# A change to a kernel

A Trainium2 kernel in raw Bass. Each change is traced through the code before it is run; then its result is given, and at the end why.

## The inputs

The reference program's inputs, by name, type and shape:

~~~text
L0_attn_a_x: float32 [2, 1024, 128]
L0_attn_a_Wq: float32 [128, 128]
L0_attn_a_Wk: float32 [128, 128]
L0_attn_a_Wv: float32 [128, 128]
L0_attn_a_Wo: float32 [128, 128]
L0_attn_b_fwd_a_logit: float32 [128]
L0_attn_b_fwd_Wx: float32 [128, 128]
L0_attn_b_fwd_bx: float32 [128]
L0_attn_b_fwd_Wgx: float32 [128, 128]
L0_attn_b_fwd_bgx: float32 [128]
L0_attn_b_fwd_Wga: float32 [128, 128]
L0_attn_b_fwd_bga: float32 [128]
L0_attn_b_fwd_Wo: float32 [128, 128]
L0_attn_b_fwd_bo: float32 [128]
L0_attn_b_bwd_a_logit: float32 [128]
L0_attn_b_bwd_Wx: float32 [128, 128]
L0_attn_b_bwd_bx: float32 [128]
L0_attn_b_bwd_Wgx: float32 [128, 128]
L0_attn_b_bwd_bgx: float32 [128]
L0_attn_b_bwd_Wga: float32 [128, 128]
L0_attn_b_bwd_bga: float32 [128]
L0_attn_b_bwd_Wo: float32 [128, 128]
L0_attn_b_bwd_bo: float32 [128]
L0_attn_b_ld_W: float32 [128, 128]
L0_attn_b_ld_b: float32 [128]
L0_ffn_weight: float32 [128, 128]
L0_ffn_alpha: float32 [1]
L0_ffn_bias: float32 [128]
L1_attn_a_Wq: float32 [128, 128]
L1_attn_a_Wk: float32 [128, 128]
L1_attn_a_Wv: float32 [128, 128]
L1_attn_a_Wo: float32 [128, 128]
L1_attn_a_bo: float32 [128]
L1_attn_b_W_query: float32 [16, 128, 8]
L1_attn_b_W_key: float32 [16, 128, 8]
L1_attn_b_W_val: float32 [16, 128, 8]
L1_attn_b_W_out: float32 [16, 8, 128]
L1_ffn_Wg: float32 [128, 8]
L1_ffn_We: float32 [128, 128]
L1_ffn_be: float32 [128]
~~~

## The kernel

This version passes the check below. Parts that the changes do not touch are left out, as marked.

~~~python
from contextlib import ExitStack
import numpy as np
import concourse.bass as bass
from concourse import mybir
ALU = mybir.AluOpType
ACT = mybir.ActivationFunctionType
AX = mybir.AxisListType
F32 = mybir.dt.float32
BF16 = mybir.dt.bfloat16
F16 = mybir.dt.float16
P = 128
B, S = 2, 1024
N = B * S
NC = N // 512
NT = N // P
H, D = 16, 8
# ... lines 17 to 19 left out
HALF = 16
QT = P - 1 - 2 * HALF
WT = -(-S // QT)
QW = WT * QT
KW = WT * P
PADW = HALF + QW + HALF + 3
# ... lines 26 to 40 left out
AHEAD_W = 5
# ... lines 42 to 45 left out
B_NAMES = ["f_a", "f_bx", "f_bgx", "f_bga", "f_bo", "b_a", "b_bx", "b_bgx", "b_bga", "b_bo", "ld_b",
           "ffn_b", "bo", "be", "alpha"]
WI = {n: i for i, n in enumerate(W_NAMES)}
BI = {n: i for i, n in enumerate(B_NAMES)}
def build(nc, xT, weights, biases, wg, out, stages=8):
    with ExitStack() as ctx:
        def sb(name, shape, dt=F32):
            return ctx.enter_context(nc.sbuf_tensor(name, shape, dt))
        def sem(name):
            return ctx.enter_context(nc.semaphore(name))
# ... lines 56 to 63 left out
        bank = [ctx.enter_context(nc.psum_tensor(f"bank{i}", [P, 512], F32)) for i in range(2)]
        wide = ctx.enter_context(nc.psum_tensor("wide", [P, 6, 512], F32))
        def bk(i):
            return wide[:, i, :] if i < 6 else bank[i - 6][:, :]
# ... lines 68 to 70 left out
        xp = sb("xp", [P, B, PADW])
        W = sb("W", [P, len(W_NAMES), P])
        bias = sb("bias", [P, len(B_NAMES)])
# ... lines 74 to 76 left out
        ones = sb("ones", [P, P])
        meanw = sb("meanw", [P, P])
# ... lines 79 to 91 left out
        bmean = sb("bmean", [P, 1])
        tern = sb("tern", [P, P])
        tg = sb("tg", [P, 2, P])
        ts_ = sb("ts_", [P, 4])
        eas = sb("eas", [P, 4])
        big = sb("big", [P, 7 * N])
        V = sb("V", [P, B * WT, H, D + 1])
        aT = sq
        xwin = xcsq[:, 0:B * KW].rearrange("p (b t k) -> p b t k", b=B, t=WT)
        scr = sb("scr", [P, B * KW + 3 * (KW + QW) // 2 + 1])
# ... lines 102 to 104 left out
        partq = partw[:, 3 * KW:3 * (KW + QW)].rearrange("p (n c) -> p n c", n=3)
        ptw = scr[:, 0:4 * QW].rearrange("p (n c) -> p n c", n=4)
        ow = scr[:, 4 * QW:4 * QW + 4 * OW].rearrange("p (n c) -> p n c", n=4)
# ... lines 108 to 116 left out
        KQs = sb("KQs", [P, PAIRS * B * QW], BF16)
# ... lines 118 to 122 left out
        nmw = sb("nmw", [P, 4, WT])
# ... lines 124 to 130 left out
        s0 = big[0:H, o:o + B * WT * P].rearrange("p (b t k) -> p b t k", b=B, t=WT)
        s0s = sb("s0s", [H, B, 4])
        s0t = sb("s0t", [P, B, WT, H])
        o0 = sb("o0", [H, B, H, D + 1])
        o0s = sb("o0s", [H, B, D + 1])
        z0 = sb("z0", [H, B, H, D])
# ... lines 137 to 155 left out
        tw = sem("tw")
        tw_sum = sem("tw_sum")
        ea_ready = sem("ea_ready")
        x_new = sem("x_new")
        ln_mean, ln_cent, ln_sq, ln_var = sem("ln_mean"), sem("ln_cent"), sem("ln_sq"), sem("ln_var")
        ln_std, ln_rstd = sem("ln_std"), sem("ln_rstd")
        ln_b, xn_ready = sem("ln_b"), sem("xn_ready")
# ... lines 163 to 169 stand in the diff
        partw_out = [sem(f"partw_out{i}") for i in range(2)]
        q0_max = sem("q0_max")
        opw_in = [sem(f"opw_in{i}") for i in range(16)]
        wx_ready, wx_read = sem("wx_ready"), sem("wx_read")
        ws_ready, ws_exp = sem("ws_ready"), sem("ws_exp")
        wv_done = sem("wv_done")
# ... lines 176 to 186 left out
        pv_done, pv_evac = sem("pv_done"), sem("pv_evac")
# ... lines 188 to 191 left out
        g0 = sem("g0")
        g0v = sem("g0v")
# ... lines 194 to 203 left out
        def bcol(name):
            return bias[:, BI[name]:BI[name] + 1]
# ... lines 206 to 209 left out
        def xn(c):
            b, o = c // 2, HALF + 512 * (c % 2)
            return xp[:, b, o:o + 512]
        def xnt(t):
            b, o = t // KT, HALF + P * (t % KT)
            return xp[:, b, o:o + P]
        QCH = ((0, 5), (5, 5), (10, 1))
        def chunks():
            for b in range(B):
                for t, n in QCH:
                    yield "q", b, xp[:, b, HALF + t * QT:HALF + (t + n) * QT], n * QT, t * QT
                for t, n in WG:
                    yield "k", b, xwin[:, b, t:t + n, :], n * P, t * P
                for t, n in WG:
                    yield "v", b, None, n * P, b * WT + t
# ... lines 225 to 286 left out
        def _(sp):
# ... lines 288 to 291 left out
            sp.dma_start(bias[:, :], biases).then_inc(w_loaded, 16)
# ... lines 293 to 301 left out
            def windowed_attention():
# ... lines 303 to 310 left out
                def load_group(g):
                    b, p0 = g // 4, g % 4 * 2
                    for odd in range(2):
# ... lines 314 to 316 left out
                        sp.dma_start(qopw[r:r + KR, p0:p0 + 2, QW * b:QW * b + QW],
                                     qw_dram[:, h, QW * b:QW * b + QW]).then_inc(opw_in[2 * g + odd], 16)
# ... lines 319 to 324 left out
                def heads_out(u):
                    b, p, r, h = place_w(u)
                    sp.wait_ge(pv_evac, u + 1)
                    sp.dma_start(ow_dram[b, h, :, :].rearrange("r (c q) -> c r q", c=4),
                                 ow[:, u % 4, :]).then_inc(o_out[u % 4], 16)
                def batch_in(b):
                    for j in range(4):
                        sp.wait_ge(o_out[j], 16 * H * (b + 1) // 4)
                    sp.dma_start(denw[:, b, :], ow_dram[b, :, D, 0:S].rearrange("h (g q) -> h g q", g=8)).then_inc(w_den, 16)
                    sp.dma_start(aT[:, S * b:S * b + S], ow_dram[b, :, 0:D, 0:S]).then_inc(w_in, 16)
# ... lines 335 to 375 left out
            def full_attentions():
# ... lines 377 to 381 left out
                def shift(i):
# ... lines 383 to 385 left out
                    at, o = S * b + 512 * y, 8 * (i % 2)
# ... lines 387 to 392 left out
                def heads_out(i):
                    s = UNITS + i
                    sp.wait_ge(pv_evac, s + 1)
                    sp.dma_start(o_dram[i // H, i % H, :, :, :].rearrange("r c q -> c r q"), of[:, s % 4, :]).then_inc(o_out[s % 4], 16)
                def block_in(blk):
                    for j in range(4):
                        sp.wait_ge(o_out[j], 16 * (UNITS + H * (blk + 1)) // 4)
                    sp.dma_start(denf[:, blk % 4, :], o_dram[blk, :, D, :, :].rearrange("h c q -> c h q")).then_inc(o_den, 16)
                    at = 512 * (blk % 4)
                    sp.dma_start(aT[:, at:at + 512], o_dram[blk, :, 0:D, :, :].rearrange("h r c q -> h r (c q)")).then_inc(o_in[blk % 4], 16)
# ... lines 403 to 412 left out
                def result_out(r):
                    for j in range(2):
                        sp.wait_ge(c_x, 2 * r + j + 1)
                        at = S * (r % 2) + 512 * j
                        sp.dma_start(out[:, at:at + 512], x[:, at:at + 512]).then_inc(stored, 16)
# ... lines 418 to 455 left out
        def _(pool):
# ... lines 457 to 521 left out
            def add_means(t):
                pool.wait_ge(mt_evac, t + 1)
                pool.tensor_tensor(mrow[:, :], mrow[:, :], mtmp[:, :], ALU.add).then_inc(mt_add, 1)
# ... lines 525 to 530 left out
            def chain(r, name):
# ... lines 532 to 537 left out
                if name == "add":
                    pool.wait_ge(mx_read, m_index[r, "gate"] + 1)
                    for j in range(2):
                        c = 2 * b + j
                        pool.tensor_tensor(xch(x, c), xch(x, c), xch(xc, c), ALU.add).then_inc(c_x, 1)
# ... lines 543 to 561 left out
        def _(pe):
            def mm(o, l, r, start=True, stop=True, **kw):
                return nc.tensor.matmul(o, l, r, start=start, stop=stop, **kw)
            def track(c, i, chunk):
                for g in range(4):
                    ins = mm(bk(TRACK)[32 * g:32 * g + 32, P * c:P * c + P], wmean[:, i:i + 1].broadcast_to((P, 32)),
# ... lines 568 to 570 left out
            def layernorm(k, tracked, after=None):
                def mean(c):
# ... lines 573 to 578 left out
                    for g in range(4):
                        ins = mm(bk(TRACK)[32 * g:32 * g + 32, P * c:P * c + P], meanw[:, 0:32],
# ... lines 581 to 583 left out
                    mm(bk(MEAN[c % 2]), meanw[:, :], xch(x, c)).then_inc(ln_mean, 1)
                def variance(c):
# ... lines 586 to 588 left out
                    for g in range(4):
                        ins = mm(bk(4 + c % 2)[32 * g:32 * g + 32, 0:P], meanw[:, 0:32], xch(sq, c)[:, P * g:P * g + P])
                    ins.then_inc(ln_var, 1)
                def spread(c):
# ... lines 593 to 595 left out
                    else:
                        pe.wait_ge(xn_ready, NC * k + c)
# ... lines 598 to 613 left out
                    after(0)
                spread(3)
                if after:
                    for c in range(1, NC):
# ... lines 618 to 628 stand in the diff
                    if n >= CBUF:
                        was, count = free[n - CBUF]
                        if was == "v":
# ... lines 632 to 637 stand in the diff
                            ins = mm(bk(n % CBUF)[:, (t - at) * P:(t - at + 1) * P], xwin[:, t // WT, t % WT, :], wn)
                        free.append(("v", n - m + 1))
                    else:
                        ins = mm(bk(n % CBUF)[:, 0:cols], wn, mov)
                        m += 1
                        free.append((kind, m))
                    ins.then_inc(proj_mm, 1)
            def project_full(layer):
                done = []
                for n, (kind, c, m) in enumerate(halves(layer)):
# ... lines 648 to 653 left out
                    pe.wait_ge(xn_ready, NC * (2 * layer + 2) + c + 1)
                    o, wn = bk(4 + n % CBUF), w("w%s%d" % (kind, layer))
                    if kind == "v":
# ... lines 657 to 659 left out
                    else:
                        ins = mm(o, wn, xn(c))
                        done.append((kind, m + 1))
                    ins.then_inc(fp_mm, 1)
            def zero_scores(b):
                if b:
                    pe.wait_ge(g0a, 1)
                for t in range(0, WT, 5):
                    k = min(5, WT - t)
                    cols = kf[:, b * KW + t * P:b * KW + (t + k) * P].rearrange("p (t k) -> p t k", k=P)
                    ins = mm(bk(3 + t // 5)[0:H, 0:k * QT].rearrange("p (t k) -> p t k", k=QT),
                             q0m[:, b, :], cols[:, :, HALF:HALF + QT])
                ins.then_inc(g0, 1)
            def zero_turn():
                pe.wait_ge(g0a, 2)
                for b in range(B):
                    for t in range(WT):
                        ins = nc.tensor.transpose(bk(6)[:, (b * WT + t) * H:(b * WT + t + 1) * H],
                                                  s0[:, b, t, :], ident[0:H, 0:H])
                ins.then_inc(g0, 1)
            def zero_values():
                pe.wait_ge(g0v, 4)
                for b in range(B):
                    for t in range(WT):
                        ins = mm(bk(7)[0:H, 160 * b:160 * b + H * (D + 1)], s0t[:, b, t, :],
                                 V[:, b * WT + t, :, :].rearrange("p h d -> p (h d)"),
                                 start=(t == 0), stop=(t == WT - 1))
                ins.then_inc(g0, 1)
            def zero_column():
                pe.wait_ge(g0v, 14)
                for b in range(B):
                    ins = mm(bk(7)[:, 400 + b:401 + b], z0[:, b, :, :].rearrange("p h d -> p (h d)"),
                             ones[0:H, 0:1])
                ins.then_inc(g0, 1)
            def keep_busy(count, o):
                cols = maskk[:, :, :].rearrange("p t k -> p (t k)")[:, 0:512]
                for _ in range(count):
                    mm(o, identb[:, :], cols)
            def windowed_attention():
# ... lines 699 to 706 stand in the diff
                    n = len(WG) * u + g
                    t, k = WG[g]
                    if g == 0 and u % H % 4 < 2:
                        pe.wait_ge(opw_in[2 * (4 * (u // H) + u % H // 4) + u % 2], 32)
                    if n >= 3:
                        pe.wait_ge(wx_read, n - 2)
                    mm(bk(g)[0:QT, 0:k * P], identb[0:QT, 0:QT],
                       maskq[0:QT, t:t + k, :].rearrange("p t k -> p (t k)"))
                def maximum(u, g, y):
                    b, p, r, h = place_w(u)
                    t = WG[g][0]
                    q0, k0 = QW * b + QT * y, KW * b + P * y
                    ins = mm(bk(g)[0:QT, (y - t) * P:(y - t + 1) * P], qopw[r:r + KR, p, q0:q0 + QT],
# ... lines 720 to 722 left out
                def mask_scores(u, g):
# ... lines 724 to 731 left out
                    mm(bk(3 + g)[:, 0:k * QT], identb[:, :], maskk[:, t:t + k, :].rearrange("p t k -> p (t k)"))
                def scores(u, g, y):
                    b, p, r, h = place_w(u)
                    t = WG[g][0]
                    q0, k0 = QW * b + QT * y, KW * b + P * y
                    ins = mm(bk(3 + g)[:, (y - t) * QT:(y - t + 1) * QT], kopw[r:r + KR + 2, p, k0:k0 + P],
                             qopw[r:r + KR + 2, p, q0:q0 + QT], start=False, stop=True, skip_group_check=True)
                    if y == t + WG[g][1] - 1:
                        ins.then_inc(ws_ready, 1)
                def values(u):
                    b, p, r, h = place_w(u)
                    pe.wait_ge(ws_exp, len(WG) * (u + 1))
# ... lines 744 to 750 stand in the diff
                        for c in range(4):
                            y = 3 * c + j
                            if y < WT:
                                ins = mm(bk(6 + u % 2)[32 * c:32 * c + D + 1, QT * j:QT * j + QT],
                                         V[:, b * WT + y, h, :], ptw[:, u % 4, QT * y:QT * y + QT])
                    ins.then_inc(wv_done, 1)
                pe.wait_ge(q0_const, 1)
                pe.wait_ge(g0v, 1)
                for u in range(AHEAD_W):
# ... lines 760 to 767 left out
                        zero_scores(1)
                    if u == 3:
                        zero_turn()
# ... lines 771 to 780 stand in the diff
                        if ahead:
                            mask_maximum(u + AHEAD_W, g)
                        for y in range(t, t + k):
                            scores(u, g, y)
                            if ahead:
                                maximum(u + AHEAD_W, g, y)
                        if g == 1 and u:
                            values(u - 1)
                values(UNITS - 1)
            def spread_means():
                pe.wait_ge(xn_ready, NC * 5)
                pe.wait_ge(mt_add, 4)
                for c in range(NC):
                    for g in range(4):
# ... lines 795 to 797 left out
            def full_attentions():
# ... lines 799 to 829 left out
                def values(i, t):
# ... lines 831 to 833 left out
                    if t == 0:
                        pe.wait_ge(pv_evac, UNITS + i)
                    for c in range(4):
                        ins = mm(bk(7)[32 * c:32 * c + D + 1, 0:P], V[:, b * KT + t, h, :],
# ... lines 838 to 840 left out
                def chain(r, name):
# ... lines 842 to 861 left out
                    if name in ("var1", "var2"):
                        for t in range(KT):
                            if t % 4 == 0:
                                pe.wait_ge(c_square, 2 * norms(r, name) + t // 4 + 1)
                            at = S * b + P * t
# ... lines 867 to 922 left out
            def project_out_window():
# ... lines 924 to 932 left out
                pe.wait_ge(pv_evac, UNITS)
                pe.wait_ge(g0v, 16)
# ... lines 935 to 939 left out
            def ffn(k, c):
                if c == 0:
                    pe.wait_ge(tw, 5)
                pe.wait_ge(xn_ready, NC * (1 + 2 * k) + c + 1)
# ... lines 944 to 947 left out
            def recurrent():
                pe.wait_ge(xn_ready, NC * 3)
# ... lines 950 to 976 left out
            for stage in range(5):
                if stage in (0, 2):
                    layernorm(stage, stage)
# ... lines 980 to 986 stand in the diff
                    layernorm(stage, stage, lambda c: ffn(stage // 2, c))
                if stage == 2:
                    recurrent()
# ... lines 990 to 995 left out
        def _(act):
            def fn(o, i, f, **kw):
                return nc.scalar.activation(o, i, f, **kw)
            def layernorm(k, tracked):
# ... lines 1000 to 1005 left out
                def root(c):
                    act.wait_ge(ln_var, NC * k + c + 1)
                    fn(ln_std_s[:, P * c:P * c + P], bk(4 + c % 2)[:, 0:P], ACT.Sqrt, bias=epsc[:, 0:1]).then_inc(ln_std, 1)
# ... lines 1009 to 1026 left out
                    square(3)
                root(2)
                root(3)
            def project_window():
# ... lines 1031 to 1037 stand in the diff
                before = None
                m = 0
                for n, (kind, b, _, cols, at) in enumerate(chunks()):
                    src = bk(n % CBUF)[:, 0:cols]
                    act.wait_ge(proj_mm, n + 1)
                    if kind == "v":
                        fn(V[:, at:at + cols // P, :, 0:D], src.rearrange("p (t h d) -> p t h d", h=H, d=D),
                           ACT.Copy).then_inc(part_v, 1)
                    else:
                        if b and at == 0:
                            act.wait_ge(partw_out[int(kind == "q")], 96)
                        if kind == "k":
                            o = partk[:, :, at:at + cols]
                            fn(kf[:, b * KW + at:b * KW + at + cols], src, ACT.Copy)
                        else:
                            o = partq[:, :, at:at + cols]
                            if at == 0:
# ... lines 1055 to 1059 left out
                    if kind != "v":
                        before = m, res[:, m % CBUF, 0:cols], o[:, 1, :]
                        m += 1
            def project_full(layer):
# ... lines 1064 to 1068 left out
                for n, (kind, c, m) in enumerate(halves(layer), 3 * NC * (layer - 1)):
                    act.wait_ge(fp_mm, n + 1)
                    src = bk(4 + n % CBUF)
                    if kind == "v":
                        fn(V[:, 4 * c:4 * c + 4, :, 0:D], src.rearrange("p (t h d) -> p t h d", h=H, d=D),
                           ACT.Copy).then_inc(fp_v, 1)
                    else:
                        k = int(kind == "q")
# ... lines 1077 to 1081 left out
                    before = (k, c, m) if kind != "v" else None
            def query_zero():
                for b in range(B):
                    act.wait_ge(g0v, 2 + b)
                    for t in range(0, WT, 5):
                        k = min(5, WT - t)
                        n = min(k * QT, S - t * QT)
                        src = bk(3 + t // 5)[0:H, 0:n]
                        dst = s0[:, b, t:t + k, HALF:HALF + QT] if n == k * QT else s0[:, b, t, HALF:HALF + n]
                        if n == k * QT:
                            src = src.rearrange("p (t k) -> p t k", k=QT)
                        ins = fn(dst, src, ACT.Exp, bias=s0s[:, b, 1:2], scale=SCALE)
                    ins.then_inc(g0a, 1)
            def windowed_attention():
                for k in range(2):
                    act.wait_ge(partw_out[k], 96 * B)
                def weights(u, g):
# ... lines 1099 to 1103 left out
                    fn(ptw[:, u % 4, QT * t:QT * (t + k)], bk(3 + g)[:, 0:k * QT], ACT.Exp,
                       scale=SCALE).then_inc(ws_exp, 1)
                def values_out(u):
# ... lines 1107 to 1109 left out
                    fn(ow[:, u % 4, :], bk(6 + u % 2)[:, 0:OW], ACT.Copy).then_inc(pv_evac, 1)
# ... lines 1111 to 1116 left out
            def full_attentions():
# ... lines 1118 to 1124 left out
                def values_out(i):
# ... lines 1126 to 1128 left out
                    fn(of[:, s % 4, :], bk(7)[:, 0:P], ACT.Copy).then_inc(pv_evac, 1)
                def chain(r, name):
# ... lines 1131 to 1139 left out
                    if name in ("we0", "we1"):
# ... lines 1141 to 1144 left out
                        fn(mgb[:, 512 * j:512 * j + 512], bk(4 + e % 3), ACT.Identity, bias=bcol("be")).then_inc(sc_exp, 1)
# ... lines 1146 to 1167 left out
            def recurrent():
                def r(ins):
                    ins.then_inc(r_act, 1)
                for c in range(NC):
                    act.wait_ge(xn_ready, NC * 2 + c + 1)
# ... lines 1173 to 1175 left out
                for d in range(2):
                    p = "fb"[d]
                    for c in range(NC):
                        act.wait_ge(r_pe, 3 * NC * d + c + 1)
                        r(fn(rg[:, 1 + d, 512 * c:512 * c + 512], bk(c), ACT.Identity, bias=bcol(p + "_bx")))
                    for c in range(NC):
                        k = 2 * ((NC * d + c) % 2)
                        act.wait_ge(r_pe, 3 * NC * d + NC + 2 * c + 2)
                        r(fn(rb[:, 0, 512 * (NC * d + c):512 * (NC * d + c) + 512], bk(4 + k), ACT.Sigmoid, bias=bcol(p + "_bgx")))
                        r(fn(rb[:, 1, 512 * (NC * d + c):512 * (NC * d + c) + 512], bk(5 + k), ACT.Sigmoid, bias=bcol(p + "_bga")))
                for d in range(2):
                    for c in range(NC):
                        at = 512 * (NC * d + c)
                        act.wait_ge(r_dve, 2 * (NC * d + c) + 1)
                        r(fn(rc[:, at:at + 512], rb[:, 1, at:at + 512], ACT.Square))
                        act.wait_ge(r_act, R_SQ + 2 * (NC * d + c) + 1)
                        r(fn(rc[:, at:at + 512], rc[:, at:at + 512], ACT.Sqrt, scale=-1.0, bias=ones[:, 0:1]))
                for c in range(NC):
                    act.wait_ge(r_pe, 6 * NC + c + 1)
                    act.wait_ge(r_dve, R_HB)
                    r(fn(rg[:, 0, 512 * c:512 * c + 512], bk(c), ACT.Identity, scale=0.5, bias=eas[:, 3:4]))
# ... lines 1197 to 1212 left out
        def _(dve):
            def tt(o, a, b, op):
                return nc.vector.tensor_tensor(o, a, b, op)
            def layernorm(k):
                def centre(c):
                    dve.wait_ge(ln_mean, NC * MEANS[k] + c + 1)
                    tt(xch(x, c), xch(x, c), bk(MEAN[c % 2]), ALU.subtract).then_inc(ln_cent, 1)
                def rstd(c):
                    dve.wait_ge(ln_std, NC * k + c + 1)
                    nc.vector.reciprocal(ln_rstd_s[:, P * c:P * c + P], ln_std_s[:, P * c:P * c + P]).then_inc(ln_rstd, 1)
                def normalise(c):
                    dve.wait_ge(ln_b, NC * k + c + 1)
                    tt(quarters(xn(c)), quarters(xch(x, c)), wide[:, 0:4, P * c:P * c + P], ALU.mult).then_inc(xn_ready, 1)
# ... lines 1226 to 1231 left out
            def centre_weights():
                for i, name in enumerate(CENTRED + ("tern",)):
                    if name == "tern":
                        dve.wait_ge(tw, 5)
                    v = tern[:, :] if name == "tern" else w(name)
                    nc.vector.tensor_reduce(wsum[:, i:i + 1], v, AX.X, ALU.add).then_inc(w_sum, 1)
                dve.wait_ge(w_sum, 3)
                nc.vector.tensor_scalar(wmean[:, :], wsum[:, :], 1.0 / P, None, ALU.mult).then_inc(w_scaled, 1)
                dve.wait_ge(w_scaled, 1)
                for i, name in enumerate(CENTRED + ("tern",)):
                    v = tern[:, :] if name == "tern" else w(name)
# ... lines 1243 to 1259 stand in the diff
                dve.wait_ge(tw, 3)
                nc.vector.tensor_scalar(tg[:, 0, :], w("tern"), ts_[:, 1:2], bcol("alpha"), ALU.is_gt, ALU.mult)
                nc.vector.tensor_scalar(tg[:, 1, :], w("tern"), ts_[:, 2:3], bcol("alpha"), ALU.is_lt,
                                        ALU.mult).then_inc(tw, 1)
# ... lines 1264 to 1280 stand in the diff
                        if m >= CBUF:
                            dve.wait_ge(part3, m - CBUF + 1)
                        tt(r, bk(n % CBUF)[:, 0:cols], o[:, 0, :], ALU.subtract).then_inc(residue, 1)
# ... lines 1284 to 1286 left out
                    if kind != "v":
                        before = m, r, o
                        m += 1
            def project_full(layer):
                def third(k, c, m):
                    dve.wait_ge(fp_second, m + 1)
                    o = partf[:, k, :, 512 * (c % 2):512 * (c % 2) + 512]
                    tt(o[:, 2, :], res[:, m % 3, :], o[:, 1, :], ALU.subtract).then_inc(fp_third, 1)
                before = None
                for n, (kind, c, m) in enumerate(halves(layer), 3 * NC * (layer - 1)):
                    if kind != "v":
                        k = int(kind == "q")
# ... lines 1299 to 1301 left out
                        tt(res[:, m % 3, :], bk(4 + n % CBUF), partf[:, k, 0, 512 * (c % 2):512 * (c % 2) + 512],
# ... lines 1303 to 1305 left out
                    before = (k, c, m) if kind != "v" else None
            def zero_heads():
# ... lines 1308 to 1311 left out
                ins.then_inc(g0v, 1)
            def zero_maximum(b):
                dve.wait_ge(g0, b + 1)
                for t in range(0, WT, 5):
                    c = min(5 * QT, S - t * QT)
# ... lines 1317 to 1320 left out
                nc.vector.tensor_reduce(s0s[:, b, 0:1], q0x[:, b, :], AX.X, ALU.max).then_inc(q0_max, 1)
                dve.wait_ge(q0_max, 2 + 2 * b)
                nc.vector.tensor_scalar(s0s[:, b, 1:2], s0s[:, b, 0:1], -SCALE, None, ALU.mult).then_inc(g0v, 1)
            def zero_turned():
                dve.wait_ge(g0, 3)
                nc.vector.tensor_copy(s0t[:, :, :, :].rearrange("p b t h -> p (b t h)"),
# ... lines 1327 to 1348 stand in the diff
            def turn(j, s):
                dve.wait_ge(nm_split, s + 1)
                if j >= 4:
                    dve.wait_ge(nm_out[j % 4], 16 * (j // 4))
                nc.vector.transpose(nmt[:, j % 4, :], nms[:, j % 4, :]).then_inc(nm_turned, 1)
            def windowed_attention():
                def maximum(u, g):
                    t, k = WG[g]
                    dve.wait_ge(wx_ready, len(WG) * u + g + 1)
                    nc.vector.tensor_reduce(nmw[0:QT, u % 4, t:t + k],
                                            bk(g)[0:QT, 0:k * P].rearrange("p (t k) -> p t k", k=P),
                                            AX.X, ALU.max, negate=True).then_inc(wx_read, 1)
                def reciprocal(b):
                    dve.wait_ge(w_den, 16 * (b + 1))
                    nc.vector.reciprocal(denw[:, b, :], denw[:, b, :]).then_inc(w_rden, 1)
                for u in range(UNITS):
                    for g in range(len(WG)):
# ... lines 1366 to 1373 stand in the diff
                        zero_maximum(1)
                    if u == 3:
                        zero_turned()
                    if u == AHEAD_W:
                        zero_divide()
                    if u == H + 10:
                        reciprocal(0)
                turn(UNITS - 1, UNITS - 1)
                reciprocal(1)
            def true_x():
                dve.wait_ge(mt_spread, 1)
                dve.wait_ge(b_sum, 1)
                for c in range(NC):
                    v = quarters(xch(x, c))
                    nc.vector.scalar_tensor_tensor(v, wide[:, 0:4, P * c:P * c + P], bmean[:, 0:1], v, ALU.add,
                                                   ALU.add).then_inc(x_out, 1)
            def full_attentions():
# ... lines 1391 to 1402 left out
                def reciprocal(blk):
                    dve.wait_ge(o_den, 16 * (blk + 1))
                    v = denf[:, blk % 4, :]
                    if blk < 4:
                        d(nc.vector.tensor_scalar(v, v, DEN_EPS, None, ALU.add))
                    nc.vector.reciprocal(rdenf[:, blk % 4, :], v).then_inc(o_rden, 1)
                def chain(r, name):
# ... lines 1410 to 1419 left out
                    def wide8(t):
                        return t.unsqueeze(2).broadcast_to((P, KT, E))
                    prob, hot = me[:, ts, :], mw[:, ts, :]
                    onehot = moh[:, KT * E * b:KT * E * (b + 1)].rearrange("p (t e) -> p t e", e=E)
                    if name == "sel":
                        for j in range(2):
                            dve.wait_ge(o_in[2 * b + j], 16 * layer)
                        tt(aT[:, span], aT[:, span], both, ALU.mult).then_inc(mx_read, 1)
                    if name == "wo":
                        if layer == 1:
                            nc.vector.scalar_tensor_tensor(x[:, span], both, bcol("bo"), x[:, span], ALU.add,
                                                           ALU.add).then_inc(mx_read, 1)
                        else:
                            tt(x[:, span], both, x[:, span], ALU.add).then_inc(mx_read, 1)
                    if name in ("mean1", "mean2"):
                        tt(xc[:, span], x[:, span], both, ALU.subtract).then_inc(mx_read, 1)
                    if name in ("var1", "var2"):
                        nc.vector.tensor_scalar(lns[:, 0, ts], wide[:, k, 0:KT], LN_EPS, None, ALU.add).then_inc(mx_read, 1)
                    if name in ("rstd1", "rstd2"):
                        dve.wait_ge(c_std, norms(r, name) + 1)
                        nc.vector.reciprocal(lns[:, 1, ts], lns[:, 0, ts]).then_inc(c_rstd, 1)
                    if name in ("norm1", "norm2"):
                        tt(xp[:, b, HALF:HALF + S], xc[:, span], both, ALU.mult).then_inc(mx_read, 1)
                    if name == "logits":
                        logits = wide[:, k, 0:KT * E].rearrange("p (t e) -> p t e", e=E)
                        d(nc.vector.tensor_reduce(small(0), logits, AX.X, ALU.max))
                        tt(prob, logits, wide8(small(0)), ALU.subtract).then_inc(mx_read, 1)
# ... lines 1447 to 1452 left out
                    if name == "onehot":
# ... lines 1454 to 1456 left out
                        tt(onehot, hot, wide8(small(4)), ALU.is_equal).then_inc(c_onehot, 1)
                    if name == "count":
# ... lines 1459 to 1465 left out
                        tt(mloc[:, ts, :], before, mt2[:, :, ts].rearrange("p e t -> p t e"), ALU.add).then_inc(mx_read, 1)
# ... lines 1467 to 1470 left out
                        tt(mgate[:, ts], small(5), small(3), ALU.mult).then_inc(c_gate, 1)
                    if name == "gate":
                        dve.wait_ge(sc_exp, s_index[r, "we1"] + 1)
                        tt(xc[:, span], both, mgb[:, :], ALU.mult).then_inc(mx_read, 1)
# ... lines 1475 to 1487 left out
                for tick in range(END):
# ... lines 1489 to 1495 left out
                    if c == 3 and tick // 4 % H == 2 and H < tick // 4 < ALL_SLOTS:
                        reciprocal(tick // 4 // H - 1)
                    if tick == 4 * ALL_SLOTS:
                        reciprocal(7)
                    for r, name in steps_at(tick):
                        chain(r, name)
            def add_projection():
                for c in range(NC):
                    dve.wait_ge(w_in, 16 * (c // 2 + 1))
                    dve.wait_ge(rb_mm, c + 1)
                    tt(xch(aT, c), xch(aT, c), bk(c), ALU.mult).then_inc(at_out, 1)
                    if c == 2:
                        dve.wait_ge(at_out, 3)
                        nc.vector.tensor_copy(aT.rearrange("p (b s) -> p b s", b=B)[:, :, 0:1],
                                              q0o[:, :].unsqueeze(2)).then_inc(g0v, 1)
                for c in range(NC):
                    dve.wait_ge(o_mm, c + 1)
                    tt(xch(x, c), bk(4 + c), xch(x, c), ALU.add).then_inc(x_new, 1)
            def ffn(k):
                for c in range(NC):
                    dve.wait_ge(f_mm, NC * k + c + 1)
                    nc.vector.scalar_tensor_tensor(xch(x, c), bk(4 + c), bcol("ffn_b"), xch(x, c), ALU.add,
                                                   ALU.add).then_inc(x_new, 1)
            def recurrent():
# ... lines 1520 to 1524 left out
                for d in range(2):
                    for c in range(NC):
                        at = 512 * (NC * d + c)
                        dve.wait_ge(r_act, R_G[d] + 2 * c + 2)
                        a = rb[:, 1, at:at + 512]
                        r(nc.vector.tensor_scalar(a, a, eas[:, d:d + 1], None, ALU.mult))
                        g = rb[:, 0, at:at + 512]
                        r(tt(g, g, rg[:, 1 + d, 512 * c:512 * c + 512], ALU.mult))
                for d in range(2):
                    for c in range(NC):
                        at = 512 * (NC * d + c)
                        dve.wait_ge(r_act, R_SQ + 2 * (NC * d + c) + 2)
                        dve.wait_ge(r_dve, 2 * (NC * d + c) + 2)
                        g = rb[:, 0, at:at + 512]
                        r(tt(g, g, rc[:, at:at + 512], ALU.mult))
                for d in range(2):
                    for b in range(B):
                        at = N * d + S * b
                        dve.wait_ge(r_dve, 2 * 2 * NC + 2 * NC)
                        a, g, h = rb[:, 1, at:at + S], rb[:, 0, at:at + S], rg[:, 1 + d, S * b:S * b + S]
                        if d:
                            a, g, h = a[:, ::-1], g[:, ::-1], h[:, ::-1]
                        r(nc.vector.tensor_tensor_scan(h, a, g, 0.0, ALU.mult, ALU.add))
                assert n[0] == R_SCAN, n[0]
                r(tt(eas[:, 2:3], bcol("f_bo"), bcol("b_bo"), ALU.add))
# ... lines 1550 to 1552 left out
                for c in range(NC):
                    dve.wait_ge(r_act, R_OUT + c + 1)
                    y = rg[:, 0, 512 * c:512 * c + 512]
                    r(tt(y, y, xn(c), ALU.add))
                for c in range(NC):
                    dve.wait_ge(r_pe, 7 * NC + c + 1)
                    y = rb[:, 1, 512 * c:512 * c + 512]
                    r(nc.vector.scalar_tensor_tensor(y, bk(4 + c), bcol("ld_b"), xn(c), ALU.add, ALU.add))
                    dve.wait_ge(r_dve, n[0])
                    tt(xch(x, c), y, xch(x, c), ALU.add).then_inc(x_new, 1)
            dve.wait_ge(ln_const, 1)
            for stage in range(5):
                layernorm(stage)
# ... lines 1566 to 1574 stand in the diff
                if stage in (1, 3):
                    ffn(stage // 2)
                if stage == 2:
                    recurrent()
# ... lines 1579 to 1582 left out
def kernel(**inputs):
# ... lines 1584 to 1597 left out
    bs.update(ld_b=a["L0_attn_b_ld_b"], ffn_b=a["L0_ffn_bias"], bo=a["L1_attn_a_bo"], be=a["L1_ffn_be"],
# ... lines 1599 to 1606 left out
    aps = [nc.dram_tensor(n, v.shape, F32, kind="ExternalInput").ap() for n, v in arrays.items()]
    out = nc.dram_tensor("outT", (P, N), F32, kind="ExternalOutput").ap()
# ... lines 1609 to 1611 left out
~~~

## The check

Each version is built for the chip and then run in the instruction-level simulator with its race detector on. The run must end, and the outputs must be finite and agree with the reference within bounds. A version can fail by a data race, a semaphore race, a deadlock, NaN or inf, wrong values, a read of memory that it has not written, or a refusal by the build. The simulator fills memory that was never written with NaN and refuses most reads of bytes that still belong to an earlier tile.

## Change 1, to the kernel above

~~~diff
--- before.py
+++ after.py
@@ -163,7 +163,7 @@
         w_sum, w_scaled, w_centred = sem("w_sum"), sem("w_scaled"), sem("w_centred")
         b_mean, b_centred, b_sum = sem("b_mean"), sem("b_centred"), sem("b_sum")
         mt_mm, mt_evac, mt_add, mt_spread = sem("mt_mm"), sem("mt_evac"), sem("mt_add"), sem("mt_spread")
-        win_ready = sem("win_ready")
+        win_first, win_ready = sem("win_first"), sem("win_ready")
         proj_mm = sem("proj_mm")
         part1, residue = sem("part1"), sem("residue")
         part2, part3, part_v = sem("part2"), sem("part3"), sem("part_v")
@@ -618,11 +618,10 @@
                         after(c)
             def ternary():
                 pe.wait_ge(tw, 1)
-                mm(bk(6)[:, 8:10], meanw[:, :], bias[:, BI["ld_b"]:BI["ld_b"] + 2]).then_inc(b_mean, 1)
-                mm(bk(6)[:, 0:1], ones[:, :], ts_[:, 0:1]).then_inc(tw_sum, 1)
+                mm(bk(6)[:, 408:410], meanw[:, :], bias[:, BI["ld_b"]:BI["ld_b"] + 2]).then_inc(b_mean, 1)
+                mm(bk(6)[:, 400:401], ones[:, :], ts_[:, 0:1]).then_inc(tw_sum, 1)
             def project_window():
                 pe.wait_ge(xn_ready, NC)
-                pe.wait_ge(win_ready, 3)
                 free = []
                 m = 0
                 for n, (kind, b, mov, cols, at) in enumerate(chunks()):
@@ -632,6 +631,9 @@
                             pe.wait_ge(part_v, count)
                         else:
                             pe.wait_ge(residue, count)
+                    if kind == "k" and at == 0:
+                        pe.wait_ge(win_first, b + 1)
+                        pe.wait_ge(win_ready, b + 1)
                     wn = w("w%s0" % kind)
                     if kind == "v":
                         for t in range(at, at + cols // P):
@@ -699,8 +701,6 @@
                 pe.wait_ge(part3, QK_W)
                 pe.wait_ge(part_v, CHUNKS_W - QK_W)
                 pe.wait_ge(win_const, 1)
-                pe.wait_ge(tw, 2)
-                pe.wait_ge(b_sum, 1)
                 keep_busy(2, bk(6))
                 keep_busy(20, bk(7))
                 def mask_maximum(u, g):
@@ -744,7 +744,7 @@
                     if u == 0:
                         pe.wait_ge(g0v, 4)
                     if u == 1:
-                        pe.wait_ge(g0v, 15)
+                        pe.wait_ge(g0v, 6)
                     if u >= 2:
                         pe.wait_ge(pv_evac, u - 1)
                     for j in range(3):
@@ -771,10 +771,14 @@
                 zero_values()
                 for u in range(UNITS):
                     ahead = u + AHEAD_W < UNITS
-                    if u == 1:
+                    if u == 4:
                         zero_column()
+                    if u == 8:
+                        ternary()
                     if u % 6 == 3:
                         pe.wait_ge(pv_evac, u - 1)
+                        if u == 9:
+                            pe.wait_ge(g0v, 15)
                         keep_busy(12, bk(6 + u % 2))
                     for g, (t, k) in enumerate(WG):
                         mask_scores(u, g)
@@ -980,7 +984,6 @@
                 if stage == 0:
                     pe.wait_ge(w_loaded, 48)
                     project_window()
-                    ternary()
                     windowed_attention()
                     project_out_window()
                 if stage in (1, 3):
@@ -1031,7 +1034,7 @@
                 act.wait_ge(xn_ready, NC)
                 for b in range(B):
                     act.copy(xwin[:, b, :, P - 1:P],
-                             xp[:, b, HALF:HALF + 1].unsqueeze(1).broadcast_to((P, WT, 1))).then_inc(win_ready, 1)
+                             xp[:, b, HALF:HALF + 1].unsqueeze(1).broadcast_to((P, WT, 1))).then_inc(win_first, 1)
                 def second(m, r, o):
                     act.wait_ge(residue, m + 1)
                     fn(o, r, ACT.Copy).then_inc(part2, 1)
@@ -1243,17 +1246,18 @@
                     nc.vector.tensor_scalar(v, v, wmean[:, i:i + 1], None, ALU.subtract).then_inc(w_centred, 1)
             def centre_biases():
                 dve.wait_ge(b_mean, 1)
-                m = bk(6)[:, 8:10]
+                m = bk(6)[:, 408:410]
                 nc.vector.tensor_reduce(bmean[:, :], m, AX.X, ALU.add)
                 b = bias[:, BI["ld_b"]:BI["ld_b"] + 2]
                 tt(b, b, m, ALU.subtract).then_inc(b_centred, 1)
                 dve.wait_ge(b_centred, 1)
-                tt(bmean[:, :], bmean[:, :], bk(6)[:, 9:10], ALU.add).then_inc(b_sum, 1)
-            def ternary():
+                tt(bmean[:, :], bmean[:, :], bk(6)[:, 409:410], ALU.add).then_inc(b_sum, 1)
+            def ternary_sum():
                 nc.vector.tensor_reduce(ts_[:, 0:1], w("tern"), AX.X, ALU.add,
                                         apply_absolute_value=True).then_inc(tw, 1)
+            def ternary():
                 dve.wait_ge(tw_sum, 1)
-                nc.vector.tensor_scalar(ts_[:, 1:2], bk(6)[:, 0:1], 1.0 / (P * P), 0.7,
+                nc.vector.tensor_scalar(ts_[:, 1:2], bk(6)[:, 400:401], 1.0 / (P * P), 0.7,
                                         ALU.mult, ALU.mult).then_inc(tw, 1)
                 dve.wait_ge(tw, 2)
                 nc.vector.tensor_scalar(ts_[:, 2:3], ts_[:, 1:2], -1.0, None, ALU.mult).then_inc(tw, 1)
@@ -1264,17 +1268,22 @@
                 dve.wait_ge(tw, 4)
                 tt(tern[:, :], tg[:, 0, :], tg[:, 1, :], ALU.subtract).then_inc(tw, 1)
             def project_window():
-                for b in range(B):
-                    dve.wait_ge(xn_ready, NC)
-                    for t in range(WT):
-                        ins = nc.vector.tensor_copy(xwin[:, b, t, 0:P - 1], xp[:, b, QT * t:QT * t + P - 1])
-                ins.then_inc(win_ready, 1)
+                def windows(b):
+                    over = P - 1 - QT
+                    nc.vector.tensor_copy(xwin[:, b, :, 0:QT], xp[:, b, 0:QW].rearrange("p (t k) -> p t k", k=QT))
+                    nc.vector.tensor_copy(xwin[:, b, 0:WT - 1, QT:P - 1],
+                                          xp[:, b, QT:QW].rearrange("p (t k) -> p t k", k=QT)[:, :, 0:over])
+                    nc.vector.tensor_copy(xwin[:, b, WT - 1, QT:P - 1], xp[:, b, QW:QW + over]).then_inc(win_ready, 1)
+                dve.wait_ge(xn_ready, NC)
+                windows(0)
                 def third(m, r, o):
                     dve.wait_ge(part2, m + 1)
                     tt(o[:, 2, :], r, o[:, 1, :], ALU.subtract).then_inc(part3, 1)
                 before = None
                 m = 0
                 for n, (kind, b, _, cols, at) in enumerate(chunks()):
+                    if kind == "v" and b == 0 and at == 0:
+                        windows(1)
                     if kind != "v":
                         o, r = (partk if kind == "k" else partq)[:, :, at:at + cols], res[:, m % CBUF, 0:cols]
                         dve.wait_ge(part1, m + 1)
@@ -1327,22 +1336,23 @@
                                       bk(6)[:, 0:B * WT * H]).then_inc(g0v, 1)
             def zero_divide():
                 dve.wait_ge(g0, 4)
-                k = 4
+                k = 6
                 for b in range(B):
                     tt(o0[:, b, :, :], bk(7)[0:H, 160 * b:160 * b + H * (D + 1)].rearrange("p (h d) -> p h d", h=H),
                        hmaskT[:, :, :], ALU.mult).then_inc(g0v, 1)
-                    dve.wait_ge(g0v, k + 1)
+                dve.wait_ge(g0v, 6)
+                for b in range(B):
                     nc.vector.tensor_reduce(o0s[:, b, :], o0[:, b, :, :].rearrange("p h d -> p d h"), AX.X,
                                             ALU.add).then_inc(g0v, 1)
+                    dve.wait_ge(g0v, k + 1)
+                    nc.vector.reciprocal(s0s[:, b, 2:3], o0s[:, b, D:D + 1]).then_inc(g0v, 1)
                     dve.wait_ge(g0v, k + 2)
-                    nc.vector.reciprocal(s0s[:, b, 2:3], o0s[:, b, D:D + 1]).then_inc(g0v, 1)
-                    dve.wait_ge(g0v, k + 3)
                     nc.vector.tensor_scalar(o0s[:, b, 0:D], o0s[:, b, 0:D], s0s[:, b, 2:3], None,
                                             ALU.mult).then_inc(g0v, 1)
-                    dve.wait_ge(g0v, k + 4)
+                    dve.wait_ge(g0v, k + 3)
                     tt(z0[:, b, :, :], hmaskT[:, :, 0:D], o0s[:, b, 0:D].unsqueeze(1).broadcast_to((H, H, D)),
                        ALU.mult).then_inc(g0v, 1)
-                    k += 5
+                    k += 4
             def zero_out():
                 dve.wait_ge(g0, 5)
                 nc.vector.tensor_copy(q0o[:, :], bk(7)[:, 400:400 + B]).then_inc(g0v, 1)
@@ -1366,8 +1376,16 @@
                         maximum(u, g)
                         if g == 0 and u:
                             turn(u - 1, u - 1)
-                        if u == AHEAD_W + 1 and g == 0:
+                        if u == AHEAD_W + 5 and g == 0:
                             zero_out()
+                        if u == AHEAD_W + 6 and g == 1:
+                            ternary_sum()
+                        if u == AHEAD_W + 10 and g == 1:
+                            centre_biases()
+                        if u == AHEAD_W + 11 and g == 1:
+                            ternary()
+                        if u == AHEAD_W + 13 and g == 1:
+                            centre_weights()
                     if u == 0:
                         zero_maximum(0)
                     if u == 2:
@@ -1566,9 +1584,6 @@
                 if stage == 0:
                     dve.wait_ge(w_loaded, 48)
                     project_window()
-                    ternary()
-                    centre_biases()
-                    centre_weights()
                     zero_heads()
                     windowed_attention()
                     add_projection()
~~~

### Trace

1. Hunks in order.
- A new semaphore `win_first` is added.
- PE `ternary` moves its outputs in bank 6 from columns 8:10 and 0:1 to 408:410 and 400:401.
- PE `project_window` drops `win_ready, 3` and gains per-batch waits on `win_first` and `win_ready` at the first k chunk.
- PE windowed attention drops `tw, 2` and `b_sum, 1`.
- `values(1)` waits for g0v 6 instead of 15.
- `zero_column` moves to u=4 and `ternary` to u=8, and a g0v 15 wait precedes `keep_busy` at u=9.
- ACT signals `win_first`.
- DVE splits the ternary work, copies windows per batch, and reorders `zero_divide`.
- DVE inserts `zero_out`, `ternary_sum`, `centre_biases`, `ternary` and `centre_weights` at unit slots 10, 11, 15, 16 and 18.

2. Windows: are all the bytes of xwin still written? QT = 127-32 = 95, WT = 11, QW = 1045 and `over` = 32. Columns 0:95 of window t come from `xp` 95t onward. Columns 95:127 of windows 0 to 9 come from 95(t+1) onward, 32 wide. Window 10 takes `xp[:, b, QW:QW + over]`, that is 1045:1077, which matches 950+95 onward. Column 127 comes from ACT. The coverage is equal to the old copy.

3. Are the windows ready for their readers? `windows(0)` raises `win_ready` to 1 and `windows(1)` to 2, while ACT raises `win_first` once per batch. PE waits b+1 on both at the k chunk with at=0, and that batch's v chunks follow in PE order. The q chunks read `xp`, not xwin. DVE runs `windows(1)` before the first v chunk of batch 0, earlier than any work of batch 1. No cycle appears.

4. g0v count. `zero_heads` gives 1, the maxima 2 and 3, `zero_turned` 4. `zero_divide` gives 5 and 6 from its two products, which read bank 7's columns 0:144 and 160:304. Then with k=6 the reduce, reciprocal, scale and z0 give 7, 8, 9, 10; with k=10 they give 11 to 14. The waits k+1, k+2 and k+3 name the preceding producer each time. `zero_column` waits 14, `zero_out` gives 15, and the `aT` copy gives 16, as `project_out_window` expects. The 6 in `values(1)` is enough for the reads of `zero_divide`.

5. Deadlock? `values(1)` runs in PE u=2. `zero_divide` runs after DVE slot 5, whose maxima PE issues in u=0. At u=9 PE waits 15; `zero_out` follows DVE maximum (10,0), issued in PE u=5. At u=8 PE waits `tw` 1; `ternary_sum` follows DVE maximum (11,1), issued in u=6. The printed waits close no cycle.

6. Bytes in banks 6 and 7. `values(u)` writes `QT * j:QT * j + QT` for j<3, columns 0:285. The new results sit at 400 and up. `keep_busy` covers 512 columns at u=3, 9, 15, 21, 27, all odd, so only bank 7; the g0v 15 wait at u=9 protects columns 400:402 before that overwrite. No byte is lost, and the values matmuls default neither to accumulation nor to old bits, since `mm` starts each with start=True.

7. Disjoint columns are not enough. The Trainium skill's PSUM page says that TensorE writing a bank and quadrant while ScalarE or VectorE uses it is a collision, whatever the columns. The kernel itself orders such a pair: `spread` waits `xn_ready, NC * k + c`, while `normalise` reads only columns of its own chunk. So each new access needs an order by bank.

8. `zero_column` at u=4 writes bank 7. The last bank-7 evacuation is unit 1. PE at u=3 passed `pe.wait_ge(pv_evac, u - 1)` with 2, so units 0 and 1 are out. That pair is ordered.

9. `zero_out`'s read of bank 7. It follows maximum (10,0), whose `wx_ready` comes from PE u=5, after `values(3)`. The next bank-7 write is `values(5)` in u=6, after `mask_maximum(11,1)`: n=34, wait `wx_read` 32, which maximum (10,1) supplies behind `zero_out` on DVE's strict FIFO. PE and DVE are ordered here.

10. `ternary` at u=8 writes bank 6. `values(6)` wrote bank 6 in u=7 at g=1, and ACT then reads it in `fn(ow[:, u % 4, :], bk(6 + u % 2)[:, 0:OW], ACT.Copy).then_inc(pv_evac, 1)`. Which wait holds PE until pv_evac reaches 7? `values(6)` waited pv_evac 5; `values(7)` waits 6, and only later, in u=8 at g=1; the `u % 6 == 3` wait comes at u=9. The wait `tw` 1 is met by DVE slot 11, fed by maxima of PE u=6 and independent of the evacuation of unit 6. Mask waits on exponentials of earlier scores precede that evacuation. Nothing printed orders ACT's read of bank 6 before PE's two matmuls, on all 128 partitions.

11. `centre_biases` follows maximum (15,1), n=46, `wx_read` 47. `values(10)` in PE u=11 comes after `mask_maximum(16,1)`, n=49, which waits exactly 47. That shows only the maximum done, not the reads of `bk(6)[:, 408:410]`. `values(10)` writes bank 6 with no other wait on DVE's later work. DVE `ternary` is alike: `wx_ready` for (16,1) is raised just before `values(10)`, so its read of column 400 can meet that write.

12. Remaining places. `tw` runs 1 to 5 in one DVE chain with its waits, and `ffn` still waits 5. `ternary` and `centre_biases` take one PSUM operand per instruction. Lines showing where centred weights are awaited are left out, so nothing is concluded there.

13. The forecast is a race by PSUM bank: PE's `ternary` at u=8 against ACT's evacuation of unit 6 in bank 6, met first, and then the DVE reads of columns 408 and 400 against `values(10)`. Values, counts and liveness otherwise trace clean. The remaining doubt is whether the race detector treats disjoint columns in one bank as a conflict when they are unordered.

Verdict before the run: it fails with a data race (chance of passing: 42 in 100).

### Result

The version failed with a data race.

~~~text
PsumBankConflict: PSUM bank conflict (core 0): DVE READ(bank1) and the earlier Activation READ(bank1) both use PSUM bank 1, partitions 0-31, and nothing orders them: the earlier instruction is Activation instruction #73 and engine DVE is only synchronized with Activation instructions through #71.
Prior Instruction I-13999 : ACT Activation wait:S[wv_done]>=4 out=[dt.float32@scr_set+5035:[[6496, 128], [1, 285]]] in=[dt.float32@bank1_set:[[512, 128], [1, 285]], 0, 1, 0] func=ActivationFunctionType.Copy  update:S[pv_evac]++1
Current Instruction I-18233 : DVE TensorCopy wait:S[g0]>=5 out=[dt.float32@q0o_set:[[2, 128], [1, 2]]] in=[dt.float32@bank1_set+400:[[512, 128], [1, 2]]]  update:S[g0v]++1
~~~

## Trying a fix

The message names `zero_out`'s copy of bank 7 columns 400:402 on DVE and ACT's evacuation of unit 3 (`wv_done` 4, columns 0:285). DVE knows ACT only through #71; the evacuation is #73. Moving `zero_out` to slot 10 put it after `values(3)`. Maximum (10,0) orders it behind PE, which step 9 checked, but not behind that evacuation. It needs `pv_evac` 4. The same slip stands in bank 6: PE `ternary` needs `pv_evac` 7 (step 10), and the DVE reads need the latest evacuation behind them and the next values matmuls held back (step 11). Reading between maxima (s,0) and (s,1) in an odd slot s gives the latter through `wx_read`: slot 15 with `pv_evac` 9, slot 17 with 11. Waits there keep the work spread out.

~~~diff
--- before.py
+++ after.py
@@ -619,4 +619,5 @@
             def ternary():
                 pe.wait_ge(tw, 1)
+                pe.wait_ge(pv_evac, 7)
                 mm(bk(6)[:, 408:410], meanw[:, :], bias[:, BI["ld_b"]:BI["ld_b"] + 2]).then_inc(b_mean, 1)
                 mm(bk(6)[:, 400:401], ones[:, :], ts_[:, 0:1]).then_inc(tw_sum, 1)
@@ -1247,4 +1248,5 @@
             def centre_biases():
                 dve.wait_ge(b_mean, 1)
+                dve.wait_ge(pv_evac, 9)
                 m = bk(6)[:, 408:410]
                 nc.vector.tensor_reduce(bmean[:, :], m, AX.X, ALU.add)
@@ -1258,4 +1260,5 @@
             def ternary():
                 dve.wait_ge(tw_sum, 1)
+                dve.wait_ge(pv_evac, 11)
                 nc.vector.tensor_scalar(ts_[:, 1:2], bk(6)[:, 400:401], 1.0 / (P * P), 0.7,
                                         ALU.mult, ALU.mult).then_inc(tw, 1)
@@ -1356,4 +1359,5 @@
             def zero_out():
                 dve.wait_ge(g0, 5)
+                dve.wait_ge(pv_evac, 4)
                 nc.vector.tensor_copy(q0o[:, :], bk(7)[:, 400:400 + B]).then_inc(g0v, 1)
             def turn(j, s):
@@ -1381,7 +1385,7 @@
                         if u == AHEAD_W + 6 and g == 1:
                             ternary_sum()
-                        if u == AHEAD_W + 10 and g == 1:
+                        if u == AHEAD_W + 10 and g == 0:
                             centre_biases()
-                        if u == AHEAD_W + 11 and g == 1:
+                        if u == AHEAD_W + 12 and g == 0:
                             ternary()
                         if u == AHEAD_W + 13 and g == 1:
~~~

Each side read now follows the last evacuation of its bank, and `values(5)`, `values(10)` and `values(12)` wait for `wx_read` 32, 47 and 53, which come behind the reads. The new risk is a deadlock, but PE's wait at u=8 has the offset u - 1 that `u % 6 == 3` already uses, and the DVE slots wait for evacuations of units PE issued earlier. Left-out lines around the centred weights remain the main doubt. Chance of passing: 84 in 100.

The patched version passed the check.

The run confirms that the added order satisfies the race detector and closes no cycle; the patched version was not run on a chip. The patch cures the fault. It gives up some freedom: DVE and PE now wait for evacuations, and `centre_biases` and DVE `ternary` sit at other places, the latter one slot later. No run tested the bank 6 hunks alone, so their need is traced, not proven.

## Why change 1 failed

The rule that decides the case is the one on the Trainium skill's PSUM page: order is owed by bank and quadrant, whatever the columns, and a ScalarE read against a VectorE read counts too.

Before the change, `values(1)` waited `g0v` 15, so `zero_out` preceded every bank-7 unit evacuation. The change cut that wait to 6, moved `zero_column` to u=4 and `zero_out` to slot 10, and gave `zero_out` no wait that covers ACT's evacuation of unit 3.

On a chip (not run), the page says overlapping reads raise PSUM_COLLISION and mostly return wrong data, so harm is possible whenever the two overlap.

The trace in hindsight. The forecast was right, but it rested on another pair: step 10's PE `ternary` against ACT's evacuation of unit 6 in bank 6. Step 9 stood at `zero_out` but checked only "PE and DVE are ordered here", which is true, and never compared DVE with ACT. Step 11 has the same gap: it sets the DVE reads of bank 6 against PE's writes only, not against ACT's evacuations of units 8 and 10. Step 13's "met first" is false: `zero_out` follows a maximum of PE u=5, while `ternary` sits at u=8. Step 7 left out that the PSUM page counts reads against reads. The result settles step 13's doubt: disjoint columns in one bank are reported. Steps 10 and 11 are likely further faults that the failing run did not reach, and step 10 partly rests on left-out waits. The patched version covers them with `pv_evac` 7 on PE, `pv_evac` 9 and 11 on DVE, and the reads placed at g == 0 of slots 15 and 17.

To carry over. When a PSUM result is moved into a bank that another pipeline is using, check every pair of engines on that bank and quadrant, reader against reader included, and ask which wait replaces the one that was loosened.
